# A change to a kernel

A Trainium2 kernel in raw Bass. Each change is traced through the code before it is run; then its result is given, and at the end why.

## The inputs

The reference program's inputs, by name, type and shape:

~~~text
x: float32 [6250, 128]
src: int32 [200000]
dst: int32 [200000]
edge_attr_64: float32 [200000, 64]
edge_type_8: int32 [200000]
edge_weight: float32 [200000]
L0_gnn_W: float32 [128, 128]
L0_gnn_b: float32 [128]
L1_gnn_node_proj_w: float32 [128, 128]
L1_gnn_node_proj_b: float32 [128]
L1_gnn_edge_W: float32 [2, 8, 128, 128]
L1_gnn_edge_b: float32 [2, 8, 128]
L1_gnn_gru_wih: float32 [2, 384, 128]
L1_gnn_gru_whh: float32 [2, 384, 128]
L1_gnn_gru_bih: float32 [2, 384]
L1_gnn_gru_bhh: float32 [2, 384]
L1_gnn_out_w: float32 [128, 128]
L1_gnn_out_b: float32 [128]
L2_gnn_W: float32 [8, 128, 16]
L2_gnn_a: float32 [8, 32, 1]
L2_gnn_ln_gamma: float32 [128]
L2_gnn_ln_beta: float32 [128]
L3_gnn_global_state: float32 [64]
L3_gnn_Wm1: float32 [128, 256]
L3_gnn_bm1: float32 [128]
L3_gnn_Wm2: float32 [128, 128]
L3_gnn_bm2: float32 [128]
L3_gnn_Wu1: float32 [128, 320]
L3_gnn_bu1: float32 [128]
L3_gnn_Wu2: float32 [128, 128]
L3_gnn_bu2: float32 [128]
L3_gnn_ln_g: float32 [128]
L3_gnn_ln_b: float32 [128]
~~~

## The kernel

This version passes the check below. Parts that the changes do not touch are left out, as marked.

~~~python
from contextlib import ExitStack
import concourse.bass as bass
from concourse import mybir
F32 = mybir.dt.float32
BF16 = mybir.dt.bfloat16
I32 = mybir.dt.int32
U8 = mybir.dt.uint8
U32 = mybir.dt.uint32
ALU = mybir.AluOpType
ACT = mybir.ActivationFunctionType
AX = mybir.AxisListType.X
ds = bass.ds
P = 128
D = 128
N = 6250
E = 200000
NT = -(-N // P)
NPAD = NT * P
NLAST = N - (NT - 1) * P
TC = 7
NCH = NT // TC
CW = TC * P
# ... lines 23 to 30 stand in the diff
H = 8
HD = 16
ED = 64
ACCW = NPAD + P
FAR = 1000000
# ... lines 36 to 44 left out
NB = NT * P
BK = 2 * NT
# ... lines 47 to 56 stand in the diff
    def step(self, ins):
        ins.then_inc(self.sem, 1)
        self.n += 1
        self.eng.wait_ge(self.sem, self.base + self.n)
def passed(eng, tick):
    eng.sem_inc(tick, 1)
def over(ap, n):
# ... lines 64 to 74 stand in the diff
    items_d = dram("items_d", [KCAP, 4], I32)
    src_d = dram("src_d", [P, NG * GC], I32)
    row_d = dram("row_d", [P, NG * GC], I32)
    gcn_d = dram("gcn_d", [NPAD, D])
# ... lines 79 to 85 left out
    wgt_d = dram("wgt_d", [P, NG * GC])
# ... lines 87 to 90 left out
    def sb(ctx, name, shape, dt=F32):
        return ctx.enter_context(nc.sbuf_tensor(name, shape, dt))
    def ps(ctx, name, shape):
        return ctx.enter_context(nc.psum_tensor(name, shape, F32))
    in_stage = []
    def sems(prefix, names):
        made = [nc.alloc_semaphore(name=f"{prefix}_{n}") for n in names.split()]
        in_stage.extend(made)
        return made
# ... lines 100 to 103 left out
    with ExitStack() as whole:
        tick = whole.enter_context(nc.semaphore("tick"))
        X = sb(whole, "X", [P, NPAD])
        HB = sb(whole, "HB", [P, NPAD])
        acc = sb(whole, "acc", [P, ACCW])
        dstI = sb(whole, "dstI", [P, NG * GC], I32)
# ... lines 110 to 112 left out
        ident = sb(whole, "ident", [P, P])
        ones = sb(whole, "ones", [P, P])
        wt_late = sb(whole, "wt_late", [P, (NW - W_HEADS) * P])
        w0 = sb(whole, "w0", [P, D])
        wall = sb(whole, "wall", [P, D])
        wa = sb(whole, "wa", [P, 2 * H])
        wcomb = sb(whole, "wcomb", [P, D])
        bias = sb(whole, "bias", [P, 11, D])
        bcol = sb(whole, "bcol", [P, 32])
# ... lines 122 to 132 left out
        S = sb(whole, "S", [P, NT, 2 * H])
# ... lines 134 to 138 left out
        C_PROJ, C_IH, C_HH, C_RZ = 0, 1, 7, 13
        nsum = sb(whole, "nsum", [P, 1])
        early = whole.enter_context(ExitStack())
        wt_early = sb(early, "wt_early", [P, W_HEADS * P])
        parts = early.enter_context(ExitStack())
        FLD = sb(parts, "FLD", [P, NG, 5, GC], BF16)
        KEY0 = sb(parts, "KEY0", [P, NG * GC])
        first = parts.enter_context(ExitStack())
        wgt = sb(first, "wgt", [P, NG * GC])
        def W(i, n=1):
# ... lines 149 to 308 stand in the diff
                    own.step(V.tensor_tensor(out=bias[:, B_U1, :], in0=bias[:, B_U1, :], in1=sps[:, 256:384], op=ALU.add))
                    own.step(V.tensor_copy(bias[:, B_V, :], sps[:, 384:512]))
                    dve.sem_inc(minis, 1)
                    dve.wait_ge(mini, 2)
                    own.step(V.tensor_copy(wcomb[:], sps[:, 0:128]))
        def turn_tiles(pe, out_ps, in_sb):
            for t in range(TC):
                mm = pe.transpose(out_ps[:, t * P:(t + 1) * P], in_sb[:, t * P:(t + 1) * P], ident[:])
            return mm
        def times(pe, out_ps, tiles_sb, w, width=D):
            for t in range(TC):
                mm = pe.matmul(out_ps[:, t * width:(t + 1) * width], tiles_sb[:, t * P:(t + 1) * P], w, start=True, stop=True)
            return mm
        def norm(dve, own, r, sq, st, var_ready, rooted, turn, n, k):
# ... lines 323 to 328 left out
            V.tensor_scalar(st[:, TC:2 * TC], st[:, TC:2 * TC], 1.0 / D, EPS, ALU.mult, ALU.add).then_inc(var_ready, 1)
# ... lines 330 to 333 left out
        def root(act, st, var_ready, rooted, turn, n, k):
            act.wait_ge(var_ready, turn * n + (k + 1))
            act.activation(st[:, TC:2 * TC], st[:, TC:2 * TC], ACT.Sqrt).then_inc(rooted, 1)
        def tiles3(ap):
            return ap.rearrange("p (t f) -> p t f", f=D)
        with ExitStack() as ctx:
# ... lines 340 to 354 left out
            last = acc[:, 4 * CW + NG * GC:][:, 3 * P:4 * P]
            tt = sb(ctx, "tt", [P, 3])
            ttI = sb(ctx, "ttI", [P, 1], I32)
            tps = ps(ctx, "tps", [P, 2, P])
            cps = ps(ctx, "cps", [P, 8])
            lps = ps(ctx, "lps", [P, P])
# ... lines 361 to 372 stand in the diff
                    pool.iota(kk[:], [[1, KCAP]], base=0, channel_multiplier=0,
                              allow_small_or_imprecise_dtypes=True).then_inc(iotas, 1)
                    pool.iota(kcol[:], [[P, KT]], base=0, channel_multiplier=1,
                              allow_small_or_imprecise_dtypes=True).then_inc(iotas, 1)
                    pool.iota(kf[:], [[SL, KCAP // SL + 1]], base=0, channel_multiplier=0,
                              allow_small_or_imprecise_dtypes=True).then_inc(iotas, 1)
                    own = Chain(pool, split)
                    wg3, wr3 = (w.rearrange("p (g c) -> p g c", c=GC) for w in (wgt[:], wr))
                    own.step(nc.gpsimd.tensor_copy(FLD[:, :, 2, :], wg3))
                    own.step(nc.gpsimd.tensor_tensor(out=wr3, in0=wg3, in1=FLD[:, :, 2, :], op=ALU.subtract))
                    own.step(nc.gpsimd.tensor_copy(FLD[:, :, 3, :], wr3))
                    own.step(nc.gpsimd.tensor_tensor(out=wr3, in0=wr3, in1=FLD[:, :, 3, :], op=ALU.subtract))
# ... lines 385 to 399 stand in the diff
                    own.step(V.tensor_copy(dstF[:], dstI[:]))
                    own.step(V.tensor_copy(identb[:], ident[:]))
                    own.step(V.tensor_copy(onesb[:], ones[:]))
                    own.step(V.tensor_tensor(out=trib[:], in0=iota_row[:], in1=iota_col[:].to_broadcast([P, P]), op=ALU.is_gt))
# ... lines 404 to 411 left out
                    dve.wait_ge(turned, 1)
# ... lines 413 to 426 left out
                    dve.wait_ge(iotas, 3)
                    own.step(V.tensor_scalar(sel[0:NG], kk[0:NG], gm[0:NG, 3:4], None, ALU.is_lt))
                    V.scalar_tensor_tensor(out=sel[0:NG], in0=kk[0:NG], scalar=gm[0:NG, 4:5], in1=sel[0:NG],
                                           op0=ALU.is_ge, op1=ALU.mult).then_inc(sels, 1)
# ... lines 431 to 440 left out
                    dve.sem_inc(table, 1)
# ... lines 442 to 461 left out
                @block.tensor
# ... lines 463 to 476 stand in the diff
                    pe.transpose(tps[:, 1, :], mm_[:, 1, :], ident[:]).then_inc(turned, 1)
# ... lines 478 to 486 left out
                    pe.transpose(lps[:], last, ident[:]).then_inc(lastt, 1)
                    pe.wait_ge(tcol, 1)
                    pe.transpose(lps[0:1, 0:NCH], tt[0:NCH, 1:2], ident[0:NCH, 0:NCH])
                    pe.transpose(lps[0:1, NCH:2 * NCH], tt[0:NCH, 2:3], ident[0:NCH, 0:NCH]).then_inc(trow, 1)
                    x_times_w(4, NCH)
                @block.sync
                def _(sp):
                    sp.wait_ge(table, 1)
                    sp.dma_start(items_d.rearrange("(k p) c -> p k c", p=P), itI[:]).then_inc(stored, 16)
                    sp.wait_ge(stored, 16)
        first.close()
        RECS = X[:, 0:5 * NTP * NT // 2].bitcast(BF16).rearrange("p (f b) -> p f b", f=5)
        with ExitStack() as ctx:
            ctx.callback(end_stage)
            itm = sb(ctx, "prep_itm", [P, SL, 4], I32)
# ... lines 502 to 546 left out
            with nc.Block() as block:
# ... lines 548 to 778 left out
                def _(pe):
# ... lines 780 to 830 left out
                    for q in range(NTQ):
                        if q >= 2:
                            pe.wait_ge(copied, q - 1)
# ... lines 834 to 840 left out
                    pe.matmul(over_all, nsum[:], ones[:, 0:1], start=True, stop=True).then_inc(totalled, 1)
# ... lines 842 to 848 left out
        def aggregate(name, table, index, stage, rest=None, attr=False, sl=SL):
            to = turns_o if rest else turns_to[:, (sl // SL - 1) * (NCH + 1):(sl // SL) * (NCH + 1)]
            weighted, factored = rest == "weights", rest == "factors"
            with ExitStack() as ctx:
                ctx.callback(end_stage)
                G = sb(ctx, f"{name}_G", [P, sl, GC, D])
# ... lines 855 to 857 left out
                itm = sb(ctx, f"{name}_itm", [P, sl, 4], I32)
                hs = sl // 2
                PS = ps(ctx, f"{name}_PS", [P, 8, 512])
# ... lines 861 to 864 left out
                gathered = sems(name, " ".join(f"gathered{s}" for s in range(sl)))
                items_in = sems(name, "items_in0 items_in1")
                idx_in, picked, added, product, oh_ready, chain, rows_ready, acc_ready, done = sems(
                    name, "idx_in picked added product oh_ready chain rows_ready acc_ready done")
                if rest:
                    dst2 = sb(ctx, f"{name}_dst2", [P, NG * GC], I32)
                    dsts_in, = sems(name, "dsts_in")
                if weighted:
                    wgt = sb(ctx, f"{name}_wgt", [P, NG * GC])
                if factored:
                    exs = sb(ctx, f"{name}_exs", [P, sl, GC * H])
# ... lines 876 to 893 stand in the diff
                    def _(sp):
# ... lines 895 to 897 left out
                        if weighted:
                            sp.dma_start(wgt[:], wgt_d).then_inc(dsts_in, 16)
                        n = sp.value_load(to[0:1, NCH:NCH + 1], min_val=1, max_val=KCAP // sl)
                        with sp.Fori(0, n) as i:
                            for s in range(sl):
# ... lines 903 to 912 left out
                                if attr:
                                    if s % hs == 0:
# ... lines 915 to 943 stand in the diff
                                turns(act, to, c, items)
                            run.scalar(act, c)
                    @block.gpsimd
                    def _(pool):
                        pool.wait_ge(idx_in, 16)
                        n = pool.value_load(to[0:1, NCH:NCH + 1], min_val=1, max_val=KCAP // sl)
                        with pool.Fori(0, n) as i:
# ... lines 951 to 957 left out
                            for s in range(sl):
# ... lines 959 to 962 left out
                                for c in range(GC):
                                    pool.indirect_dma_start(
                                        G[:, s, c, :], None, table,
                                        bass.IndirectOffsetOnAxis(ap=rid[:, s, c:c + 1].bitcast(U32), axis=0)
                                    ).then_inc(gathered[s], 16)
                                if s + 1 < sl and not (s + 1) % hs:
                                    pick(s + 1)
# ... lines 970 to 977 stand in the diff
                            first = 1
                            dve.wait_ge(chain, first)
                        else:
                            dve.wait_ge(dsts_in, 32 if weighted else 16)
                        def items(i):
# ... lines 983 to 997 left out
                            def own_part(s):
                                if factored:
                                    dve.wait_ge(gathered[s], i * 16 * GC + 16 * GC)
                                    dve.wait_ge(ex_in[s], i * 32 + 32)
                                    V.tensor_tensor(out=G[:, s].rearrange("p c (h j) -> p (c h) j", h=H),
                                                    in0=G[:, s].rearrange("p c (h j) -> p (c h) j", h=H),
                                                    in1=over(exs[:, s], HD),
                                                    op=ALU.mult).then_inc(rows_ready, 1)
# ... lines 1006 to 1015 stand in the diff
                                k = i * sl + s
# ... lines 1017 to 1019 left out
                                col = dve.value_load(itm[0:1, s, 1:2], min_val=0, max_val=N - 1)
                                dve.wait_ge(product, k + 1)
# ... lines 1022 to 1029 left out
                            run.vector(dve, c)
                            dve.wait_ge(done, c + 1)
# ... lines 1032 to 1061 stand in the diff
                                    pe.wait_ge(rows_ready, k + 1)
                                pe.wait_ge(added, k + sl - 1)
                                for c in range(GC):
                                    mm = pe.matmul(wp[s % 2], G[:, s, c, :], OH[:, s % 2, c, :], start=c == 0, stop=c == GC - 1)
                                mm.then_inc(product, 1)
# ... lines 1067 to 1071 left out
        def block_pass(name, recd=None):
            gcn = name == "gcn"
            with ExitStack() as ctx:
# ... lines 1075 to 1089 left out
                U = len(HU)
                W2 = 2 * U
                first_of = [sum(HU[:u]) for u in range(U)]
                rows_in = sems(name, "rows_in0 rows_in1")
                ex_in = sems(name, "ex_in0 ex_in1")
                chain, scaled, stored, part, rest, hotT, hotD, got, weighed, added, taken, back = sems(
                    name, "chain scaled stored part rest hotT hotD got weighed added taken back")
                with nc.Block() as block:
                    @block.sync
                    def _(sp):
                        if gcn:
                            sp.wait_ge(rest, 2 * NCH)
                        else:
                            for c in range(NCH):
                                sp.wait_ge(scaled, c + 1)
                                sp.dma_start(heads_d[c * CW:(c + 1) * CW].rearrange("(t p) f -> p t f", p=P),
                                             tiles3(HB[:, c * CW:(c + 1) * CW])).then_inc(stored, 16)
# ... lines 1107 to 1116 left out
                            sp.wait_ge((rows_in if gcn else ex_in)[ip], 16 * (NTP // 2))
                        if gcn:
# ... lines 1119 to 1127 stand in the diff
                        dve.sem_inc(weighed, W2)
# ... lines 1129 to 1196 left out
                    def _(act):
                        act.sem_inc(taken, 1)
                        for a in range(3):
                            for c in range(NCH):
                                at = slice(c * CW, (c + 1) * CW)
                                if a:
                                    act.wait_ge(rest, (a - 1) * NCH + c + 1)
                                elif not gcn:
                                    act.wait_ge(scaled, c + 1)
                                act.copy(H3[:, a, at], (acc if a else HB)[:, at]).then_inc(part, 1)
                        with act.Fori(0, NTP) as i:
                            act.wait_ge(added, i * U + U + 2)
                            act.copy(acc[:, ds(i * P, P)], accp).then_inc(taken, 1)
# ... lines 1210 to 1248 left out
        def banks(PS, b, n=CW):
            return PS[:, b:b + 2].rearrange("p a n -> p (a n)")[:, 0:n]
        HW_ = CW // 2
# ... lines 1252 to 1571 left out
                def _(pool):
                    pool.iota(real[:], [[P, NT]], base=0, channel_multiplier=1,
                              allow_small_or_imprecise_dtypes=True).then_inc(iotas, 1)
# ... lines 1575 to 1605 left out
                def _(pe):
                    pe.wait_ge(maxed, 1)
                    pe.transpose(mp[0:2 * H, :], mx[:], ident[:]).then_inc(turned, 1)
                    pe.wait_ge(diag, 1)
                    pe.matmul(bp[:], ones[0:2 * H, :], dg[:], start=True, stop=True).then_inc(spread, 1)
                @block.sync
                def _(sp):
                    for f, rec in enumerate((recS, recD[:])):
                        sp.dma_start(rec, rec_d[:, f, :]).then_inc(recs_in, 16)
                    sp.wait_ge(tables, 1)
                    sp.dma_start(att_d.rearrange("(t p) s -> p t s", p=P), A[:]).then_inc(stored, 16)
                    sp.dma_start(sj_d[0:NPAD].rearrange("(t p) s -> p t s", p=P),
                                 J3[:, 0:NT].rearrange("p t a s -> p t (a s)")).then_inc(stored, 16)
                    sp.dma_start(sj_d[NPAD:ACCW], zr[:]).then_inc(stored, 16)
                    sp.wait_ge(stored, 48)
                    sp.wait_ge(recs_in, 32)
# ... lines 1622 to 1630 left out
        def block_attention(name):
            with ExitStack() as ctx:
                ctx.callback(end_stage)
                U, NI = len(AU), NTP // 2
# ... lines 1635 to 1648 left out
                XP = ps(ctx, f"{name}_XP", [P, 6, 512])
# ... lines 1650 to 1659 left out
                    def _(sp):
                        with sp.Fori(0, NI) as n:
                            for ip in range(2):
                                sp.wait_ge(hotT, n * W2 + (ip + 1) * U)
                                sp.dma_start(rowsb[:, ip].rearrange("p f n -> p (f n)"),
                                             slot_d[ds(n * 2 + ip, 1)].rearrange("i f j r -> i (f j r)").to_broadcast([P, 2 * NB])
                                             ).then_inc(rows_in[ip], 16)
                        for ip in range(2):
                            sp.wait_ge(rows_in[ip], 16 * NI)
# ... lines 1669 to 1888 left out
                    def _(pool):
                        n = pool.value_load(turns_o[0:1, NCH:NCH + 1], min_val=1, max_val=KCAP // sl)
                        with pool.Fori(0, n) as i:
                            for s in range(sl):
                                pool.wait_ge(idx_ready[s], i * 16 + 16)
                                passed(pool, tick)
                                for c in range(GC):
                                    pool.indirect_dma_start(
                                        G[:, s, c, :], None, att_d,
                                        bass.IndirectOffsetOnAxis(ap=idx[:, s, c:c + 1].bitcast(U32), axis=0)
                                    ).then_inc(gathered[s], 16)
# ... lines 1900 to 1991 left out
        _, (n_rounds,) = nc.values_load_multi_w_load_instructions(rounds[:], min_val=0, max_val=ROUNDS,
                                                                   bass_reorder=False)
        with nc.If(n_rounds > 0):
# ... lines 1995 to 2000 left out
                    def _(dve):
                        own = Chain(dve, ends)
                        own.step(V.tensor_copy(b_now, rows(sj_ends[:, 0:H], NT)))
                        own.step(V.tensor_copy(b_hi, rows(sj_ends[:, 0:H], NT)))
                        own.step(V.tensor_scalar(b_lo, rows(sj_ends[:, H:2 * H], NT), -1.0, None, ALU.mult))
            with nc.Fori(0, ROUNDS):
                with ExitStack() as ctx:
                    ctx.callback(end_stage)
                    chain, drawn, stored = sems("draw", "chain drawn stored")
                    with nc.Block() as block:
# ... lines 2011 to 2032 left out
                        def _(sp):
                            sp.wait_ge(drawn, 1)
                            sp.dma_start(att_d.rearrange("(t p) s -> p t s", p=P), A[:]).then_inc(stored, 16)
                            sp.wait_ge(stored, 16)
# ... lines 2037 to 2039 left out
        block_pass("heads", recd=recD[:])
# ... lines 2041 to 2059 stand in the diff
    build(nc, *args)
    r = _run(nc, [arrays], core_ids=[0])
    return r.results[0]["out_0"]
~~~

## The check

Each version is built for the chip and then run in the instruction-level simulator with its race detector on. The run must end, and the outputs must be finite and agree with the reference within bounds. A version can fail by a data race, a semaphore race, a deadlock, NaN or inf, wrong values, a read of memory that it has not written, or a refusal by the build. The simulator fills memory that was never written with NaN and refuses most reads of bytes that still belong to an earlier tile. The race detector takes semaphore waits and drains, with what follows from them, as order. Queue order serves between TensorE's matmuls and transposes, except in the row-tile case below; on another engine it does not order a compute instruction's write after an earlier compute instruction's read, whatever the distance. It also counts as data races, when nothing orders them, two engines on one PSUM bank and 32-partition quadrant, reads included; two matmuls from different row tiles of one tiling mode into one bank and quadrant; and two Pool instructions in which different Q7 cores both read or both write the same 16 partitions, the cores being counted from each operand's start partition. A wait on an engine's compute instruction covers its earlier compute instructions. Most reads of SBUF or PSUM bytes last written under another tensor's name are refused, padding included.

## Change 1, to the kernel above

~~~diff
--- before.py
+++ after.py
@@ -23,8 +23,6 @@
 GC = 14
 GE = GC * P
 NG = -(-E // GE)
-PLAST = (E - (NG - 1) * GE) // GC
-CLAST = (E - (NG - 1) * GE) % GC
 SL = 4
 FS = 2
 T = 8
@@ -47,10 +45,11 @@
 MISS = 100000.0
 AU = [17, 16, 16]
 HU = [12, 12, 12, 13]
-assert NT == NCH * TC and NG <= P and CLAST > 0
+assert NT == NCH * TC and NG <= P and GC % 2 == 0
 W_PROJ, W_EDGE, W_IH, W_HH, W_OUT, W_HEADS, W_M1X, W_M1E, W_M1G, W_U1X, W_U1A, W_U1G, W_U2 = (
-    0, 1, 17, 23, 29, 30, 31, 32, 33, 34, 35, 36, 37)
-NW = 40
+    0, 1, 17, 23, 29, 30, 31, 32, 34, 35, 36, 37, 38)
+NW = 39
+NCOL = 50
 class Chain:
     def __init__(self, eng, sem, per_turn=0, turn=0):
         self.eng, self.sem, self.n, self.base = eng, sem, 0, turn * per_turn
@@ -64,11 +63,7 @@
     return ap.unsqueeze(2).to_broadcast([ap.shape[0], ap.shape[1], n])
 def rows(ap, n):
     return ap.unsqueeze(1).to_broadcast([ap.shape[0], n, ap.shape[1]])
-def build(nc, x, src, dst, edge_attr_64, edge_type_8, edge_weight, L0_gnn_W, L0_gnn_b, L1_gnn_node_proj_w,
-          L1_gnn_node_proj_b, L1_gnn_edge_W, L1_gnn_edge_b, L1_gnn_gru_wih, L1_gnn_gru_whh, L1_gnn_gru_bih,
-          L1_gnn_gru_bhh, L1_gnn_out_w, L1_gnn_out_b, L2_gnn_W, L2_gnn_a, L2_gnn_ln_gamma, L2_gnn_ln_beta,
-          L3_gnn_global_state, L3_gnn_Wm1, L3_gnn_bm1, L3_gnn_Wm2, L3_gnn_bm2, L3_gnn_Wu1, L3_gnn_bu1,
-          L3_gnn_Wu2, L3_gnn_bu2, L3_gnn_ln_g, L3_gnn_ln_b, out):
+def build(nc, x, xT, src, dst, edge_type, edge_weight, edge_attr, wpack, mats, rowpack, colpack, out):
     V = nc.vector
     def dram(name, shape, dt=F32):
         return nc.dram_tensor(name, shape, dt, kind="Internal").ap()
@@ -149,160 +144,81 @@
             return wt_early[:, i * P:(i + n) * P] if i < W_HEADS else wt_late[:, (i - W_HEADS) * P:(i - W_HEADS + n) * P]
         with ExitStack() as ctx:
             ctx.callback(end_stage)
-            ws = sb(ctx, "ws", [P, NW * P])
             wm2 = sb(ctx, "wm2", [P, D])
             srcI = sb(ctx, "srcI", [P, NG * GC], I32)
             typI = sb(ctx, "typI", [P, NG * GC], I32)
             rowI = sb(ctx, "rowI", [P, NG * GC], I32)
             tmpI = sb(ctx, "tmpI", [P, NG * GC], I32)
-            acol = sb(ctx, "acol", [P, 2])
-            a_blk = sb(ctx, "a_blk", [P, 2 * H])
-            hmask = sb(ctx, "hmask", [P, H])
-            h8 = sb(ctx, "h8", [P, H])
-            gcol = sb(ctx, "gcol", [ED, 1])
-            bm2c = sb(ctx, "bm2c", [P, 1])
+            cols = sb(ctx, "cols", [P, NCOL])
             vecs = sb(ctx, "vecs", [P, 2, P])
-            wps = ps(ctx, "wps", [P, 2, 512])
             sps = ps(ctx, "sps", [P, 512])
-            fill, x_in, edges_in, w_in, small_in, iotas, wtp, wtc, mini, minis, made, chain, rowed = sems(
-                "setup", "fill x_in edges_in w_in small_in iotas wtp wtc mini minis made chain rowed")
+            x_in, src_in, dst_in, typ_in, wgt_in, w_in, small_in, iotas, mini, minis, made, chain, rowed, stored = sems(
+                "setup", "x_in src_in dst_in typ_in wgt_in w_in small_in iotas mini minis made chain rowed stored")
             with nc.Block() as block:
-                w_loads = []
-                def wload(slot, ap, n=1, view=None):
-                    w_loads.append((slot, ap, n))
-                wload(W_PROJ, L1_gnn_node_proj_w)
-                for l in range(2):
-                    w_loads.append((W_EDGE + 8 * l, L1_gnn_edge_W[l].rearrange("t d h -> d t h"), 8))
-                    w_loads.append((W_IH + 3 * l, L1_gnn_gru_wih[l].rearrange("(k d) h -> d k h", k=3), 3))
-                    w_loads.append((W_HH + 3 * l, L1_gnn_gru_whh[l].rearrange("(k d) h -> d k h", k=3), 3))
-                wload(W_OUT, L1_gnn_out_w)
-                wload(W_M1X, L3_gnn_Wm1[:, 0:D])
-                wload(W_U1X, L3_gnn_Wu1[:, 0:D])
-                wload(W_U1A, L3_gnn_Wu1[:, D:2 * D])
-                wload(W_U2, L3_gnn_Wu2)
-                half_loads = [
-                    (W_M1E * P, L3_gnn_Wm1[:, D:D + ED]), (W_M1E * P + ED, L3_gnn_Wm1[:, D:D + ED]),
-                    (W_M1G * P, L3_gnn_Wm1[:, D + ED:D + 2 * ED]), (W_U1G * P, L3_gnn_Wu1[:, 2 * D:2 * D + ED])]
-                bias_loads = [L0_gnn_b, L1_gnn_out_b, L2_gnn_ln_gamma, L2_gnn_ln_beta, L3_gnn_bm1, L3_gnn_bu1,
-                              L3_gnn_bu2, L3_gnn_ln_g, L3_gnn_ln_b, L3_gnn_bm2]
-                col_loads = [(C_PROJ, 1, L1_gnn_node_proj_b.rearrange("(p a) -> p a", a=1))]
-                for l in range(2):
-                    col_loads.append((C_IH + 3 * l, 3, L1_gnn_gru_bih[l].rearrange("(k p) -> p k", k=3)))
-                    col_loads.append((C_HH + 3 * l, 3, L1_gnn_gru_bhh[l].rearrange("(k p) -> p k", k=3)))
-                NWL = len(w_loads) + len(half_loads) + 1
-                NSL = 4 + len(bias_loads) + len(col_loads)
                 @block.sync
                 def _(sp):
-                    sp.wait_ge(fill, 6)
-                    body = E // GE * GE
-                    for tile, array in ((dstI, dst), (srcI, src), (typI, edge_type_8), (wgt, edge_weight)):
-                        sp.dma_start(tile[:, 0:(NG - 1) * GC].rearrange("p (g c) -> p g c", c=GC),
-                                     array[0:body].rearrange("(g p c) -> p g c", p=P, c=GC)).then_inc(edges_in, 16)
-                        sp.dma_start(tile[0:PLAST, (NG - 1) * GC:],
-                                     array[body:body + PLAST * GC].rearrange("(p c) -> p c", c=GC)).then_inc(edges_in, 16)
-                        sp.dma_start(tile[PLAST:PLAST + 1, (NG - 1) * GC:(NG - 1) * GC + CLAST],
-                                     array[body + PLAST * GC:E].unsqueeze(0)).then_inc(edges_in, 16)
-                    sp.dma_start(X[:, 0:NPAD - P].rearrange("p (t f) -> p t f", f=D),
-                                 x[0:NPAD - P, :].rearrange("(t p) f -> p t f", p=P)).then_inc(x_in, 16)
-                    sp.dma_start(X[0:NLAST, NPAD - P:], x[NPAD - P:N, :]).then_inc(x_in, 16)
-                    for slot, ap, n in w_loads:
-                        view = ws[:, slot * P:(slot + n) * P]
-                        sp.dma_start(view if n == 1 else view.rearrange("p (n h) -> p n h", n=n), ap).then_inc(w_in, 16)
-                    for col, ap in half_loads:
-                        sp.dma_start(ws[:, col:col + ED], ap).then_inc(w_in, 16)
-                    sp.dma_start(wm2[:], L3_gnn_Wm2).then_inc(w_in, 16)
-                    sp.dma_start(w0[:], L0_gnn_W).then_inc(small_in, 16)
-                    sp.dma_start(wall[:].rearrange("i (h j) -> i h j", h=H),
-                                 L2_gnn_W.rearrange("h i j -> i h j")).then_inc(small_in, 16)
-                    for b, ap in enumerate(bias_loads):
-                        sp.dma_start(bias[:, b, :], ap.unsqueeze(0).to_broadcast([P, D])).then_inc(small_in, 16)
-                    sp.dma_start(gcol[:], L3_gnn_global_state.rearrange("(p a) -> p a", a=1)).then_inc(small_in, 16)
-                    sp.dma_start(bm2c[:], L3_gnn_bm2.rearrange("(p a) -> p a", a=1)).then_inc(small_in, 16)
-                    with nc.allow_non_contiguous_dma("a few columns of biases"):
-                        for col, n, ap in col_loads:
-                            sp.dma_start(bcol[:, col:col + n], ap).then_inc(small_in, 16)
-                        for t in range(2):
-                            for h in range(H):
-                                sp.dma_start(acol[h * HD:(h + 1) * HD, t:t + 1],
-                                             L2_gnn_a[h, t * HD:(t + 1) * HD, :]).then_inc(small_in, 16)
-                    sp.wait_ge(edges_in, 12 * 16)
-                    for table, tile in ((src_d, srcI), (wgt_d, wgt), (row_d, rowI)):
-                        if tile is rowI:
-                            sp.wait_ge(rowed, 1)
-                        sp.dma_start(table, tile[:]).then_inc(edges_in, 16)
-                    sp.wait_ge(edges_in, 15 * 16)
-                    sp.wait_ge(x_in, 32)
+                    sp.dma_start(srcI[:], src).then_inc(src_in, 16)
+                    sp.dma_start(dstI[:], dst).then_inc(dst_in, 16)
+                    sp.dma_start(typI[:], edge_type).then_inc(typ_in, 16)
+                    sp.dma_start(wgt[:], edge_weight).then_inc(wgt_in, 16)
+                    sp.dma_start(HB[:], xT).then_inc(x_in, 16)
+                    sp.dma_start(w0[:], mats[:, 0:D]).then_inc(small_in, 16)
+                    sp.dma_start(cols[:], colpack).then_inc(small_in, 16)
+                    sp.dma_start(wall[:], mats[:, D:2 * D]).then_inc(small_in, 16)
+                    sp.dma_start(bias[:, 0:10, :].rearrange("p a n -> p (a n)"), rowpack.to_broadcast([P, 10 * D])).then_inc(small_in, 16)
+                    sp.dma_start(wm2[:], mats[:, 2 * D:3 * D]).then_inc(w_in, 16)
+                    sp.dma_start(wt_late[:], wpack[:, W_HEADS * P:NW * P]).then_inc(w_in, 16)
+                    sp.dma_start(wt_early[:], wpack[:, 0:W_HEADS * P]).then_inc(w_in, 16)
+                    sp.wait_ge(src_in, 16)
+                    sp.dma_start(src_d, srcI[:]).then_inc(stored, 16)
+                    sp.wait_ge(wgt_in, 16)
+                    sp.dma_start(wgt_d, wgt[:]).then_inc(stored, 16)
+                    sp.wait_ge(rowed, 1)
+                    sp.dma_start(row_d, rowI[:]).then_inc(stored, 16)
+                    sp.wait_ge(stored, 3 * 16)
+                    sp.wait_ge(x_in, 16)
                 @block.gpsimd
                 def _(pool):
                     pool.iota(iota_row[:], [[1, P]], base=0, channel_multiplier=0,
                               allow_small_or_imprecise_dtypes=True).then_inc(iotas, 1)
                     pool.iota(iota_colI[:], [[0, 1]], base=0, channel_multiplier=1).then_inc(iotas, 1)
-                    pool.iota(h8[:], [[-HD, H]], base=0, channel_multiplier=1,
-                              allow_small_or_imprecise_dtypes=True).then_inc(iotas, 1)
-                    pool.memset(X[:, NPAD - P:], 0.0).then_inc(fill, 1)
-                    pool.memset(dstI[:, (NG - 1) * GC:], FAR).then_inc(fill, 1)
-                    pool.memset(srcI[:, (NG - 1) * GC:], 0).then_inc(fill, 1)
-                    pool.memset(typI[:, (NG - 1) * GC:], 0).then_inc(fill, 1)
-                    pool.memset(wgt[:, (NG - 1) * GC:], 0.0).then_inc(fill, 1)
-                    pool.memset(ws[:], 0.0).then_inc(fill, 1)
                 @block.tensor
                 def _(pe):
-                    pe.wait_ge(w_in, 16 * NWL)
-                    pe.wait_ge(made, 1)
+                    pe.wait_ge(w_in, 16 * 3)
                     pe.wait_ge(made, 2)
-                    for q in range(NW // 4):
-                        if q >= 2:
-                            pe.wait_ge(wtc, q - 1)
-                        for j in range(4):
-                            mm = pe.transpose(wps[:, q % 2, j * P:(j + 1) * P], ws[:, (4 * q + j) * P:(4 * q + j + 1) * P],
-                                              ident[:])
-                        mm.then_inc(wtp, 1)
-                    pe.wait_ge(wtc, NW // 4)
-                    pe.wait_ge(made, 3)
-                    pe.matmul(sps[:, 0:16], W(W_HEADS), a_blk[:], start=True, stop=True)
+                    pe.matmul(sps[:, 0:16], W(W_HEADS), cols[:, 32:32 + 2 * H], start=True, stop=True)
                     pe.matmul(sps[:, 128:256], vecs[0:ED, 0, :], W(W_M1G)[0:ED, :], start=True, stop=True)
                     pe.matmul(sps[:, 256:384], vecs[0:ED, 0, :], W(W_U1G)[0:ED, :], start=True, stop=True)
                     pe.matmul(sps[:, 384:512], vecs[:, 1, :], W(W_U1A), start=True, stop=True).then_inc(mini, 1)
                     pe.wait_ge(minis, 1)
                     pe.matmul(sps[:, 0:128], wm2[:], W(W_U1A), start=True, stop=True).then_inc(mini, 1)
-                @block.scalar
-                def _(act):
-                    for q in range(NW // 4):
-                        act.wait_ge(wtp, q + 1)
-                        for j in range(0, 4, 2):
-                            cp = act.copy(W(4 * q + j, 2), wps[:, q % 2, j * P:(j + 2) * P])
-                        cp.then_inc(wtc, 1)
                 @block.vector
                 def _(dve):
                     own = Chain(dve, chain)
-                    dve.wait_ge(iotas, 3)
+                    dve.wait_ge(iotas, 2)
                     own.step(V.tensor_copy(iota_col[:], iota_colI[:]))
                     own.step(V.memset(ones[:], 1.0))
                     V.tensor_tensor(out=ident[:], in0=iota_row[:], in1=iota_col[:].to_broadcast([P, P]),
                                     op=ALU.is_equal).then_inc(made, 1)
-                    dve.wait_ge(small_in, 16 * (2 + len(bias_loads) + 2 + len(col_loads) + 2 * H))
-                    dve.wait_ge(w_in, 16 * NWL)
-                    V.tensor_copy(ws[:, W_HEADS * P:(W_HEADS + 1) * P], wall[:]).then_inc(made, 1)
-                    own.step(V.tensor_scalar(hmask[:], h8[:], 0.0, None, ALU.is_ge))
-                    own.step(V.tensor_scalar(h8[:], h8[:], float(HD), None, ALU.is_lt))
-                    own.step(V.tensor_tensor(out=hmask[:], in0=hmask[:], in1=h8[:], op=ALU.mult))
-                    for t in range(2):
-                        own.step(V.tensor_scalar(a_blk[:, t * H:(t + 1) * H], hmask[:], acol[:, t:t + 1], None, ALU.mult))
-                    own.step(V.tensor_scalar(vecs[0:ED, 0, :], ones[0:ED, :], gcol[:, 0:1], None, ALU.mult))
-                    own.step(V.tensor_scalar(vecs[:, 1, :], ones[:], bm2c[:, 0:1], None, ALU.mult))
-                    V.tensor_tensor(out=bcol[:, C_RZ:C_RZ + 6], in0=bcol[:, C_IH:C_IH + 6], in1=bcol[:, C_HH:C_HH + 6],
-                                    op=ALU.add).then_inc(made, 1)
-                    dve.wait_ge(edges_in, 12 * 16)
-                    V.scalar_tensor_tensor(out=rowI[:], in0=srcI[:], scalar=float(T), in1=typI[:],
-                                           op0=ALU.mult, op1=ALU.add).then_inc(rowed, 1)
-                    dve.wait_ge(rowed, 1)
-                    own.step(V.tensor_single_scalar(typI[:], srcI[:], 7, op=ALU.arith_shift_right))
+                    dve.wait_ge(src_in, 16)
+                    dve.wait_ge(dst_in, 16)
+                    own.step(V.tensor_single_scalar(rowI[:], srcI[:], 7, op=ALU.arith_shift_right))
                     own.step(V.tensor_single_scalar(tmpI[:], dstI[:], 7, op=ALU.arith_shift_right))
-                    own.step(V.scalar_tensor_tensor(out=KEY0[:], in0=tmpI[:], scalar=float(NT), in1=typI[:],
+                    own.step(V.scalar_tensor_tensor(out=KEY0[:], in0=tmpI[:], scalar=float(NT), in1=rowI[:],
                                                     op0=ALU.mult, op1=ALU.add))
                     for f, ends in enumerate((srcI, dstI)):
                         own.step(V.tensor_single_scalar(tmpI[:], ends[:], P - 1, op=ALU.bitwise_and))
                         own.step(V.tensor_scalar(FLD[:, :, f, :], tmpI[:].rearrange("p (g c) -> p g c", c=GC), 1.0, None, ALU.add))
+                    dve.wait_ge(typ_in, 16)
+                    V.scalar_tensor_tensor(out=rowI[:], in0=srcI[:], scalar=float(T), in1=typI[:],
+                                           op0=ALU.mult, op1=ALU.add).then_inc(rowed, 1)
+                    dve.wait_ge(small_in, 16 * 4)
+                    own.step(V.tensor_copy(bcol[:], cols[:, 0:32]))
+                    own.step(V.tensor_scalar(vecs[0:ED, 0, :], ones[0:ED, :], cols[0:ED, 48:49], None, ALU.mult))
+                    own.step(V.tensor_scalar(vecs[:, 1, :], ones[:], cols[:, 49:50], None, ALU.mult))
+                    V.tensor_tensor(out=bcol[:, C_RZ:C_RZ + 6], in0=bcol[:, C_IH:C_IH + 6], in1=bcol[:, C_HH:C_HH + 6],
+                                    op=ALU.add).then_inc(made, 1)
+                    dve.wait_ge(made, 2)
                     dve.wait_ge(mini, 1)
                     own.step(V.tensor_copy(wa[:], sps[:, 0:16]))
                     own.step(V.tensor_tensor(out=bias[:, B_M1, :], in0=bias[:, B_M1, :], in1=sps[:, 128:256], op=ALU.add))
@@ -361,12 +277,9 @@
             ips = ps(ctx, "ips", [P, KT, 4])
             iotas, mins, turned, nwin, cums, sels, itp, table, stored, chain, lastm, lastt, tcol, trow = sems(
                 "items", "iotas mins turned nwin cums sels itp table stored chain lastm lastt tcol trow")
-            xs = acc[:, 0:2 * CW].rearrange("p (a n) -> p a n", a=2)
-            xT = acc[:, 2 * CW:4 * CW].rearrange("p (a n) -> p a n", a=2)
             wr = acc[:, 4 * CW:4 * CW + NG * GC]
-            xp = ps(ctx, "xp", [P, CW])
-            hp = ps(ctx, "hp", [P, CW])
-            staged, xturned, xcopied, product, taken, split = sems("h", "staged xturned xcopied product taken split")
+            hp = ps(ctx, "hp", [P, 2, CW])
+            product, taken, split = sems("h", "product taken split")
             with nc.Block() as block:
                 @block.gpsimd
                 def _(pool):
@@ -385,15 +298,9 @@
                     own.step(nc.gpsimd.tensor_copy(FLD[:, :, 4, :], wr3))
                 @block.scalar
                 def _(act):
-                    for c in range(2):
-                        act.copy(xs[:, c], X[:, c * CW:(c + 1) * CW]).then_inc(staged, 1)
                     for c in range(NCH):
-                        act.wait_ge(xturned, c + 1)
-                        act.copy(xT[:, c % 2], xp[:]).then_inc(xcopied, 1)
-                        if c + 2 < NCH:
-                            act.copy(xs[:, c % 2], X[:, (c + 2) * CW:(c + 3) * CW]).then_inc(staged, 1)
                         act.wait_ge(product, c + 1)
-                        act.copy(HB[:, c * CW:(c + 1) * CW], hp[:]).then_inc(taken, 1)
+                        act.copy(HB[:, c * CW:(c + 1) * CW], hp[:, c % 2]).then_inc(taken, 1)
                 @block.vector
                 def _(dve):
                     own = Chain(dve, chain)
@@ -463,14 +370,9 @@
                 def _(pe):
                     def x_times_w(c0, c1):
                         for c in range(c0, c1):
-                            pe.wait_ge(staged, c + 1)
-                            if c >= 1:
-                                pe.wait_ge(xcopied, c)
-                            turn_tiles(pe, xp, xs[:, c % 2]).then_inc(xturned, 1)
-                            pe.wait_ge(xcopied, c + 1)
-                            if c >= 1:
-                                pe.wait_ge(taken, c)
-                            times(pe, hp, xT[:, c % 2], w0[:]).then_inc(product, 1)
+                            if c >= 2:
+                                pe.wait_ge(taken, c - 1)
+                            times(pe, hp[:, c % 2], HB[:, c * CW:(c + 1) * CW], w0[:]).then_inc(product, 1)
                     x_times_w(0, 1)
                     pe.wait_ge(mins, 1)
                     pe.transpose(tps[:, 0, :], mm_[:, 0, :], ident[:])
@@ -876,18 +778,10 @@
                     ex_in = sems(name, " ".join(f"ex_in{s}" for s in range(sl)))
                 dst_of = dst2 if rest else dstI
                 if attr:
-                    at_ = sb(ctx, f"{name}_at", [P, sl, GC, ED])
-                    atT = sb(ctx, f"{name}_atT", [P, GC // 2, P])
-                    tp = PS[:, 0:2].rearrange("p a n -> p (a n)")[:, 0:GC // 2 * P].rearrange("p (q n) -> p q n", n=P)
-                    ep = [PS[:, 2 + 2 * a:4 + 2 * a].rearrange("p a n -> p (a n)")[:, 0:GC // 2 * P].rearrange(
-                        "p (q n) -> p q n", n=P) for a in range(2)]
+                    at_ = sb(ctx, f"{name}_at", [P, sl, GC // 2, P])
+                    ep = PS[:, 0:4].rearrange("p b (h n) -> p (b h) n", h=2)[:, 0:GC // 2]
                     attr_in = sems(name, " ".join(f"attr_in{s}" for s in range(sl)))
-                    turned, copied, ep_ready, summed, at_zeroed = sems(
-                        name, "at_turned at_copied ep_ready summed at_zeroed")
-                    full = (NG - 1) * GE
-                    at_rows = edge_attr_64[0:full, :].rearrange("(g p c) f -> g p (c f)", p=P, c=GC)
-                    at_last = edge_attr_64[full:full + PLAST * GC, :].rearrange("(p c) f -> p (c f)", c=GC)
-                    at_rest = edge_attr_64[full + PLAST * GC:E, :].rearrange("(p c) f -> p (c f)", c=CLAST)
+                    ep_ready, summed = sems(name, "ep_ready summed")
                 run = stage(ctx, name, PS, buf, st, acc_ready, done)
                 with nc.Block() as block:
                     @block.sync
@@ -915,29 +809,15 @@
                                         sp.wait_ge(items_in[s // hs], i * 16 + 16)
                                         passed(sp, tick)
                                     g = sp.value_load(itm[0:1, s, 2:3], min_val=0, max_val=NG - 1)
-                                    sp.wait_ge(at_zeroed, 1)
-                                    with sp.If(g < NG - 1):
-                                        g = sp.value_load(itm[0:1, s, 2:3], min_val=0, max_val=NG - 2)
-                                        sp.dma_start(at_[:, s].rearrange("p c f -> p (c f)"),
-                                                     at_rows[ds(g, 1)].rearrange("a p f -> (a p) f")).then_inc(attr_in[s], 32)
-                                    with sp.Else():
-                                        at = at_[:, s].rearrange("p c f -> p (c f)")
-                                        sp.dma_start(at[0:PLAST], at_last).then_inc(attr_in[s], 16)
-                                        sp.dma_start(at[PLAST:PLAST + 1, 0:CLAST * ED], at_rest).then_inc(attr_in[s], 16)
+                                    sp.dma_start(at_[:, s].rearrange("p q n -> p (q n)"),
+                                                 edge_attr[ds(g, 1)].rearrange("a p n -> (a p) n")).then_inc(attr_in[s], 16)
                         run.sync(sp)
                     @block.scalar
                     def _(act):
                         def items(i):
-                            def attr_copy(s):
-                                act.wait_ge(turned, i * sl + s + 1)
-                                act.copy(atT[:], tp).then_inc(copied, 1)
-                            attr_copy(0)
-                            attr_copy(1)
                             for s in range(sl):
                                 act.wait_ge(summed, i * sl + s + 1)
                                 act.activation(G[:, s], G[:, s], ACT.Relu).then_inc(rows_ready, 1)
-                                if s + 2 < sl:
-                                    attr_copy(s + 2)
                         run.before(act)
                         with act.Fori(0, NCH) as c:
                             if attr:
@@ -970,8 +850,6 @@
                     @block.vector
                     def _(dve):
                         dve.sem_inc(added, sl)
-                        if attr:
-                            V.memset(at_[:], 0.0).then_inc(at_zeroed, 1)
                         first = 0
                         if not rest:
                             V.memset(acc[:], 0.0).then_inc(chain, 1)
@@ -1006,10 +884,8 @@
                                 if attr:
                                     dve.wait_ge(gathered[s], i * 16 * GC + 16 * GC)
                                     dve.wait_ge(ep_ready, i * sl + s + 1)
-                                    for a in range(2):
-                                        ga = G[:, s].rearrange("p (q a) f -> p q a f", a=2)[:, :, a, :]
-                                        last = V.tensor_tensor(out=ga, in0=ga, in1=ep[a], op=ALU.add)
-                                    last.then_inc(summed, 1)
+                                    ga = G[:, s].rearrange("p (q a) f -> p q (a f)", a=2)
+                                    V.tensor_tensor(out=ga, in0=ga, in1=ep, op=ALU.add).then_inc(summed, 1)
                             one_hot(0)
                             own_part(0)
                             for s in range(sl):
@@ -1032,30 +908,18 @@
                     @block.tensor
                     def _(pe):
                         def items(i):
-                            def attr_turn(s):
-                                pe.wait_ge(attr_in[s], i * 32 + 32)
-                                for c in range(GC // 2):
-                                    mm = pe.transpose(tp[:, c, :], at_[:, s, 2 * c:2 * c + 2].rearrange("p a f -> p (a f)"),
-                                                      ident[:])
-                                mm.then_inc(turned, 1)
                             def attr_product(s):
-                                pe.wait_ge(copied, i * sl + s + 1)
-                                for c in range(GC):
-                                    h = c % 2 * ED
-                                    mm = pe.matmul(ep[c % 2][:, c // 2, :], atT[h:h + ED, c // 2, :],
-                                                   W(W_M1E)[h:h + ED, :], start=True, stop=True)
+                                pe.wait_ge(attr_in[s], i * 16 + 16)
+                                for q in range(GC // 2):
+                                    mm = pe.matmul(ep[:, q, :], at_[:, s, q, :], W(W_M1E, 2), start=True, stop=True)
                                 mm.then_inc(ep_ready, 1)
                             if attr:
-                                attr_turn(0)
                                 attr_product(0)
-                                attr_turn(1)
                             for s in range(sl):
                                 k = i * sl + s
                                 if attr and s + 1 < sl:
                                     pe.wait_ge(summed, k + 1)
                                     attr_product(s + 1)
-                                    if s + 2 < sl:
-                                        attr_turn(s + 2)
                                 pe.wait_ge(gathered[s], i * 16 * GC + 16 * GC)
                                 pe.wait_ge(oh_ready, k + 1)
                                 if factored or attr:
@@ -1119,9 +983,8 @@
                             sp.wait_ge(hotT, NTP * U + W2)
                             sp.dma_start(tiles3(HB[:]), gcn_d.rearrange("(t p) f -> p t f", p=P)).then_inc(back, 16)
                             sp.wait_ge(hotD, NTP * U)
-                            sp.dma_start(tiles3(X[:, 0:NPAD - P]), x[0:NPAD - P, :].rearrange("(t p) f -> p t f", p=P)).then_inc(back, 16)
-                            sp.dma_start(X[0:NLAST, NPAD - P:], x[NPAD - P:N, :]).then_inc(back, 16)
-                            sp.wait_ge(back, 48)
+                            sp.dma_start(X[:], x).then_inc(back, 16)
+                            sp.wait_ge(back, 32)
                     @block.vector
                     def _(dve):
                         dve.sem_inc(hotT, W2)
@@ -2041,19 +1904,71 @@
         aggregate("gat_edges", heads_d, src_d, gat_end, rest="factors", sl=FS)
         gat.close()
         aggregate("mpnn_edges", msg_d, src_d, mpnn_end, attr=True, sl=SL)
-_INS = ['x', 'src', 'dst', 'edge_attr_64', 'edge_type_8', 'edge_weight', 'L0_gnn_W', 'L0_gnn_b', 'L1_gnn_node_proj_w',
-        'L1_gnn_node_proj_b', 'L1_gnn_edge_W', 'L1_gnn_edge_b', 'L1_gnn_gru_wih', 'L1_gnn_gru_whh', 'L1_gnn_gru_bih',
-        'L1_gnn_gru_bhh', 'L1_gnn_out_w', 'L1_gnn_out_b', 'L2_gnn_W', 'L2_gnn_a', 'L2_gnn_ln_gamma', 'L2_gnn_ln_beta',
-        'L3_gnn_global_state', 'L3_gnn_Wm1', 'L3_gnn_bm1', 'L3_gnn_Wm2', 'L3_gnn_bm2', 'L3_gnn_Wu1', 'L3_gnn_bu1',
-        'L3_gnn_Wu2', 'L3_gnn_bu2', 'L3_gnn_ln_g', 'L3_gnn_ln_b']
+_INS = ['x', 'xT', 'src', 'dst', 'edge_type', 'edge_weight', 'edge_attr', 'wpack', 'mats', 'rowpack', 'colpack']
+def by_partition(np, a, fill):
+    full = np.full(NG * GE, fill, dtype=a.dtype)
+    full[0:E] = a
+    return full.reshape(NG, P, GC).transpose(1, 0, 2).reshape(P, NG * GC)
+def lay_out(np, x, src, dst, edge_attr_64, edge_type_8, edge_weight, L0_gnn_W, L0_gnn_b, L1_gnn_node_proj_w,
+            L1_gnn_node_proj_b, L1_gnn_edge_W, L1_gnn_edge_b, L1_gnn_gru_wih, L1_gnn_gru_whh, L1_gnn_gru_bih,
+            L1_gnn_gru_bhh, L1_gnn_out_w, L1_gnn_out_b, L2_gnn_W, L2_gnn_a, L2_gnn_ln_gamma, L2_gnn_ln_beta,
+            L3_gnn_global_state, L3_gnn_Wm1, L3_gnn_bm1, L3_gnn_Wm2, L3_gnn_bm2, L3_gnn_Wu1, L3_gnn_bu1,
+            L3_gnn_Wu2, L3_gnn_bu2, L3_gnn_ln_g, L3_gnn_ln_b):
+    f32 = np.float32
+    nodes = np.zeros((NPAD, D), f32)
+    nodes[0:N] = x
+    attr = np.zeros((NG * GE, ED), f32)
+    attr[0:E] = edge_attr_64
+    w = np.zeros((P, NW, P), f32)
+    w[:, W_PROJ] = L1_gnn_node_proj_w.T
+    for l in range(2):
+        for t in range(T):
+            w[:, W_EDGE + 8 * l + t] = L1_gnn_edge_W[l, t].T
+        for k in range(3):
+            w[:, W_IH + 3 * l + k] = L1_gnn_gru_wih[l, k * D:(k + 1) * D].T
+            w[:, W_HH + 3 * l + k] = L1_gnn_gru_whh[l, k * D:(k + 1) * D].T
+    w[:, W_OUT] = L1_gnn_out_w.T
+    heads = L2_gnn_W.transpose(1, 0, 2).reshape(D, D)
+    w[:, W_HEADS] = heads.T
+    w[:, W_M1X] = L3_gnn_Wm1[:, 0:D].T
+    for a in range(2):
+        w[a * ED:(a + 1) * ED, W_M1E + a] = L3_gnn_Wm1[:, D:D + ED].T
+    w[0:ED, W_M1G] = L3_gnn_Wm1[:, D + ED:].T
+    w[:, W_U1X] = L3_gnn_Wu1[:, 0:D].T
+    w[:, W_U1A] = L3_gnn_Wu1[:, D:2 * D].T
+    w[0:ED, W_U1G] = L3_gnn_Wu1[:, 2 * D:].T
+    w[:, W_U2] = L3_gnn_Wu2.T
+    col = np.zeros((P, NCOL), f32)
+    col[:, 0] = L1_gnn_node_proj_b
+    for l in range(2):
+        col[:, 1 + 3 * l:4 + 3 * l] = L1_gnn_gru_bih[l].reshape(3, P).T
+        col[:, 7 + 3 * l:10 + 3 * l] = L1_gnn_gru_bhh[l].reshape(3, P).T
+    for t in range(2):
+        for h in range(H):
+            col[h * HD:(h + 1) * HD, 32 + t * H + h] = L2_gnn_a[h, t * HD:(t + 1) * HD, 0]
+    col[0:ED, 48] = L3_gnn_global_state
+    col[:, 49] = L3_gnn_bm2
+    return {
+        'x': nodes.reshape(NT, P, D).transpose(1, 0, 2).reshape(P, NPAD),
+        'xT': nodes.T,
+        'src': by_partition(np, src, 0), 'dst': by_partition(np, dst, FAR),
+        'edge_type': by_partition(np, edge_type_8, 0), 'edge_weight': by_partition(np, edge_weight, 0.0),
+        'edge_attr': attr.reshape(NG, P, GC // 2, 2, ED).transpose(0, 3, 4, 2, 1).reshape(NG, P, GC // 2 * P),
+        'wpack': w.reshape(P, NW * P),
+        'mats': np.concatenate([L0_gnn_W, heads, L3_gnn_Wm2], axis=1),
+        'rowpack': np.concatenate([L0_gnn_b, L1_gnn_out_b, L2_gnn_ln_gamma, L2_gnn_ln_beta, L3_gnn_bm1, L3_gnn_bu1,
+                                   L3_gnn_bu2, L3_gnn_ln_g, L3_gnn_ln_b, L3_gnn_bm2])[None, :],
+        'colpack': col,
+    }
 def kernel(**inputs):
     import concourse.bacc as _bacc
     import numpy as _np
     from concourse.bass_utils import run_bass_kernel_spmd as _run
     nc = _bacc.Bacc("TRN2", target_bir_lowering=False, num_devices=1)
+    laid = lay_out(_np, **{name: _np.asarray(a) for name, a in inputs.items()})
     arrays, args = {}, []
     for name in _INS:
-        a = _np.ascontiguousarray(inputs[name])
+        a = _np.ascontiguousarray(laid[name])
         arrays[f"in_{name}"] = a
         args.append(nc.dram_tensor(f"in_{name}", a.shape, mybir.dt.from_np(a.dtype), kind="ExternalInput").ap())
     args.append(nc.dram_tensor("out_0", (N, D), F32, kind="ExternalOutput").ap())
~~~

### Trace

1. The hunks in order.
- Constants: PLAST and CLAST go, W_* indices shift, NW=39, NCOL=50.
- build signature: takes packed arrays.
- Setup stage: loads into srcI, dstI, typI, wgt, HB, w0, cols, wall, bias, wm2, wt_late and wt_early. Semaphores are src_in, dst_in, typ_in, wgt_in, stored and others. The ws transposes and the wps PSUM go.
- Items stage: xs, xT and xp go. hp becomes `[P, 2, CW]`. staged, xturned and xcopied go.
- Items ScalarE and TensorE loops: run on HB and hp[:, c % 2].
- aggregate, attr path: at_ has a new shape, ep is PS banks 0 to 3, attr_in counts 16 per trip, at_zeroed, turned and copied go.
- block_pass: X is reloaded by one DMA, back 32.
- Host: lay_out builds the arrays.

2. Constants. N=6250 gives NT=49, NPAD=6272, TC=7, NCH=7, CW=896. GE=14*128=1792 and NG=112, so GC % 2 == 0 and NG <= 128 hold. W_M1E=32 covers slots 32 and 33, then 34 to 38 follow, so NW=39. W_HEADS=30 splits the tables: wt_early has 30 slots and wt_late has 9. `wpack[:, W_HEADS * P:NW * P]` has 9*128 columns, which matches.

3. Setup, first loads. Does every consumer wait for its own bytes? DVE waits `src_in` 16 and `dst_in` 16 before the shifts, `typ_in` 16 before the rowI product, and `small_in` 64 for the four loads w0, cols, wall and bias. Each is the full count of that semaphore, so partial completions of several DMAs cannot satisfy them. TensorE waits `w_in` 48, again the full total, and `made` 2. The second made increment follows DVE's small_in wait, so cols is covered for `cols[:, 32:48]`. PE's operand wm2 is inside w_in. The wgt tile and x_in are waited on by SP before the block ends.

4. Setup, reuse of rowI. It first holds src>>7 and is read by the KEY0 step, whose Chain step waits. The later write with `then_inc(rowed, 1)` therefore comes after a completed read, and SP waits rowed before storing row_d. tmpI is rewritten only after own.step waits. `bcol` is written by a chained copy and then updated in place, and DVE waits made 2. vecs and ident are covered by the same made 2. This hunk is ordered.

5. Setup values. cols 32+t*8+h holds a in rows h*16 to h*16+15, which is the old masked a_blk. Column 48 holds the global state and 49 bm2. heads.T in slot 30 is the old transposed wall. sps is one bank; PE's second write to it waits minis, which DVE raises after its chained reads. No conflict.

6. Items stage, input. HB now holds x transposed, [128, 6272], and the matmul takes `HB[:, c*CW + t*P ...]` as lhsT, so the output row is a node and rhs is w0: values are right. ScalarE overwrites HB chunk c only after `product >= c+1`, which TensorE raises on the last matmul of chunk c, so HB itself is ordered in place.

7. Items stage, PSUM. What does `hp = ps(ctx, "hp", [P, 2, CW])` occupy? One half is 896*4 = 3584 bytes, not a multiple of 2048. With hp starting on a bank, half 0 is bytes 0 to 3583: bank 0 and the first 1536 bytes of bank 1. Half 1 is bytes 3584 to 7167: the last 512 bytes of bank 1, then banks 2 and 3. Each 128-column matmul output is 512 bytes at a multiple of 512, so no output crosses a bank. But bank 1 belongs to both halves: elements 512 to 895 of half 0 (tiles 4, 5, 6) and tile 0 of half 1.

8. Do the semaphores keep the engines apart in bank 1? PE has `if c >= 2: pe.wait_ge(taken, c - 1)`; ScalarE has `act.wait_ge(product, c + 1)` and copies `hp[:, c % 2]`.
- c=2: PE needs taken 1, so only chunk 0's copy is finished. PE writes half 0, tiles 4 to 6 in bank 1, while ScalarE may read half 1's tile 0 for chunk 1, also bank 1.
- c=5, in the printed `x_times_w(4, NCH)`: PE needs taken 4, meaning chunks 0 to 3 are copied. Chunk 4's product 5 has just been raised, so ScalarE starts reading half 0 through bank 1. PE at once writes tile 0 of half 1, bank 1, all four quadrants.
- c=6, last: needs taken 5, writes half 0 with ScalarE's copy of chunk 5 (half 1) unordered.
No wait makes the write for chunk c follow the copy of chunk c-1. The Trainium skill's PSUM page says any two engines on one bank and quadrant at once collide, even at disjoint columns. The old code had a single hp and waited `taken, c`, which did order them.

9. Could the allocation move the split to a bank edge? The base would have to lie 512 bytes past an edge. Sizes beside it are tps 1024, cps 32 and lps 512 bytes. If tensors take whole banks, tps, cps, lps, ips and hp use 1+1+1+1+4 = 8 banks, which fits, and hp begins on an edge. If they were packed without padding, cps's 32 bytes would put lps and hp at odd offsets, and an hp output of 512 bytes would cross a bank. So the split in step 7 stands.

10. attr path. ep view: four banks, two 256-wide pieces each, first seven taken, so each [128,256] output is 1 KiB within a bank. lhsT rows are (a, f) from the host transpose (0,3,4,2,1), and W(W_M1E,2) is block diagonal, so column block a carries edge 2q+a, matching `"p (q a) f -> p q (a f)"`. attr_product(s+1) waits summed k+1 before rewriting ep. For the next trip's product 0, PE has already waited rows_ready for the last item, which ScalarE raises after summed. SP's wait guarding at_ reuse is in left-out lines 903 to 912. Each attr_in gets one 16 per trip and is waited at i*16+16.

11. block_pass. `back` totals 16+16=32 and is waited in full. X is loaded whole after hotD, as before; zero rows come from the host.

12. Weighing. The setup, attr and reload parts close on their waits. The finding is bank 1 shared by the two halves of hp, with TensorE's writes for chunk c unordered against ScalarE's read of chunk c-1, from the early items stage on and on every schedule that double buffering permits. It is met before any value is compared. The forecast is a PSUM bank conflict reported as a data race.

Verdict before the run: it fails with a data race (chance of passing: 4 in 100).

### Result

The version failed with a data race.

~~~text
PsumBankConflict: PSUM bank conflict (core 0): PE WRITE(hp) and the earlier Activation READ(hp) both use PSUM bank 5, partitions 0-31, and nothing orders them: the earlier instruction is Activation instruction #1 and engine PE is only synchronized with Activation instructions through #0.
Prior Instruction I-181 : ACT TensorCopy wait:S[h_product]>=1 out=[dt.float32@HB_set:[[6272, 128], [1, 896]]] in=[dt.float32@hp_set:[[1792, 128], [1, 896]]]  update:S[h_taken]++1
Current Instruction I-322 :  PE Matmult out=[dt.float32@hp_set+896:[[1792, 128], [1, 128]]] in=[dt.float32@w0_set:[[128, 128], [1, 128]], dt.float32@HB_set+896:[[6272, 128], [1, 128]]] start_tensor_calc=True stop_tensor_calc=True tile_size=(128, 128) tile_position=(0, 0) 
~~~

## Trying a fix

Steps 7 and 8 found it: bank 5 is the shared second bank of hp. I-181 is ScalarE's copy of chunk 0; I-322 writes chunk 1's first tile at hp+896. Each half needs banks of its own; that keeps the double buffering, which waiting for the previous copy would undo.

~~~diff
--- before.py
+++ after.py
@@ -279,5 +279,5 @@
                 "items", "iotas mins turned nwin cums sels itp table stored chain lastm lastt tcol trow")
             wr = acc[:, 4 * CW:4 * CW + NG * GC]
-            hp = ps(ctx, "hp", [P, 2, CW])
+            hp = ps(ctx, "hp", [P, 2, 1024])
             product, taken, split = sems("h", "product taken split")
             with nc.Block() as block:
@@ -301,5 +301,5 @@
                     for c in range(NCH):
                         act.wait_ge(product, c + 1)
-                        act.copy(HB[:, c * CW:(c + 1) * CW], hp[:, c % 2]).then_inc(taken, 1)
+                        act.copy(HB[:, c * CW:(c + 1) * CW], hp[:, c % 2, 0:CW]).then_inc(taken, 1)
                 @block.vector
                 def _(dve):
~~~

Each half is now 4096 bytes, exactly two banks, and the wait for taken c - 1 covers the last read of the half being rewritten. The tensor grows from 7168 to 8192 bytes, still four banks, likely 4 to 7, so PSUM should fit. The columns past CW are never read. The main risk is a hidden fault in the attr path: its product for the next chunk now writes banks 0 to 3 without the old wait on copied, and the stage's waits are left out. Chance of passing: 77 in 100.

The patched version passed the check.

The run confirms that giving each half whole banks removes the reported conflict, and that the enlarged tensor fits and no second fault follows; it was not run on a chip. It cures the fault, adds no wait and keeps the double buffering, giving up only 1024 bytes of unused PSUM per partition. The forecast's risk in the attr path rested on left-out lines and did not show. The printed lines show no other place to mend.

## Why change 1 failed

The deciding rule is the one on the Trainium skill's PSUM page: two engines on one bank and quadrant need an order, even at disjoint columns. Before the change a single hp and the wait for `taken` c before `times` gave it. On a chip an overlap raises PSUM_COLLISION, and the skill page says colliding reads mostly return wrong data, so a run on a chip could end with that error and with wrong values in `HB` (not run).

The trace in hindsight. Steps 7 and 8 decided it, and both hold. Step 8 worked c=2, 5 and 6 but not c=1, the reported pair, where there is no `taken` wait at all; its general sentence covers it. Step 9 rested on a guess for `ips`, whose KT is not printed, and on whole-bank padding; the message's bank fits a start on a bank edge. Step 10 left the guard on `at_` to left-out lines; the patched version, which keeps that code, passed, and this settles it for the check.

To carry over. When one PSUM buffer becomes two halves with a looser wait, compute each half's bytes against the 2048-byte bank: if the boundary falls inside a bank, the engines on the two halves still need an order wherever they touch that bank in the same quadrant.
